# A change to a kernel

A Trainium2 kernel in raw Bass for eight cores. Each change is traced through the code before it is run; then its result is given, and at the end why.

## The inputs

From the reference program:

~~~python
kernel_name = 'mk_seq_postln_d1_jaxref_2048_489fbf'
def setup_inputs(seed: int = 0):
    np.random.seed(seed)
    _w = jnp.asarray
    def _L0_attn_setup():
        import jax, jax.numpy as jnp
        import numpy as np
        B, S, H = (4, 2048, 2048)
        key = jax.random.key(seed)
        k1, k2, k3 = jax.random.split(key, 3)
        xav_qkv = float(np.sqrt(6.0 / (H + 3 * H)))
        xav_out = float(np.sqrt(6.0 / (H + H)))
        return {'hidden_states': jax.random.normal(k1, (B, S, H), dtype=jnp.float32), 'w_qkv': jax.random.uniform(k2, (3 * H, H), minval=-xav_qkv, maxval=xav_qkv, dtype=jnp.float32), 'b_qkv': jnp.zeros((3 * H,), dtype=jnp.float32), 'w_out': jax.random.uniform(k3, (H, H), minval=-xav_out, maxval=xav_out, dtype=jnp.float32), 'b_out': jnp.zeros((H,), dtype=jnp.float32)}
    _L0_attn_in = _L0_attn_setup()
    def _L0_ffn_setup():
        import jax, jax.numpy as jnp
        import numpy as np
        B, S, D, H = (8, 4096, 2048, 5120)
        def ternarize_weight(w):
            abs_mean = jnp.maximum(jnp.mean(jnp.abs(w)), 1e-05)
            thr = 0.7 * abs_mean
            one = jnp.ones((), dtype=w.dtype)
            q = jnp.where(w > thr, one, jnp.where(w < -thr, -one, jnp.zeros((), dtype=w.dtype)))
            return w + jax.lax.stop_gradient(q * abs_mean - w)
        key = jax.random.key(seed)
        k1, k2, k3 = jax.random.split(key, 3)
        x = jax.random.normal(k1, (B, S, D), dtype=jnp.float32)
        w_fc = jax.random.normal(k2, (H, D), dtype=jnp.float32) / np.sqrt(D).astype(np.float32)
        w_proj = jax.random.normal(k3, (D, H), dtype=jnp.float32) / np.sqrt(H).astype(np.float32)
        return {'x': x, 'w_fc': w_fc, 'w_proj': w_proj}
    _L0_ffn_in = _L0_ffn_setup()
    _d = {
        "L0_attn_hidden_states": _L0_attn_in["hidden_states"],
        "L0_attn_w_qkv": _L0_attn_in["w_qkv"],
        "L0_attn_b_qkv": _L0_attn_in["b_qkv"],
        "L0_attn_w_out": _L0_attn_in["w_out"],
        "L0_attn_b_out": _L0_attn_in["b_out"],
        "L0_ffn_w_fc": _L0_ffn_in["w_fc"],
        "L0_ffn_w_proj": _L0_ffn_in["w_proj"],
    }
    _x0 = _d["L0_attn_hidden_states"]
    _d["L0_attn_hidden_states"] = jax.random.normal(jax.random.fold_in(jax.random.key(seed), 1), (8, 2048, 2048), dtype=_x0.dtype)
    del _x0
    return _d
~~~

## The kernel

This version passes the check below. Parts that the changes do not touch are left out, as marked.

~~~python
import contextlib
import numpy as np
import concourse.bass as bass
import concourse.mybir as mybir
from concourse.bass_utils import run_bass_kernel_spmd
F32 = mybir.dt.float32
BF16 = mybir.dt.bfloat16
FP16 = mybir.dt.float16
FP8 = mybir.dt.float8e4
AL = mybir.AluOpType
AF = mybir.ActivationFunctionType
AX = mybir.AxisListType
KB = 1024
ENGINES = ("sync", "gpsimd", "scalar", "vector", "tensor")
ENGSEM = {"vector": "sV", "scalar": "sA", "gpsimd": "sG", "tensor": "sP"}
ORDER = (1, 6, 7, 5, 2, 3, 4)
BANK = {1: 0, 2: 0, 6: 1, 5: 1, 3: 1, 7: 2, 4: 2}
OPENS = (1, 6, 7)
SLICED = (1, 2, 4, 5, 7, 6, 3)
# ... lines 20 to 24 left out
class Prog:
    def __init__(self, nc):
        self.nc = nc
        self.queue = {e: [] for e in ENGINES}
        self.total = {}
    def op(self, eng, fn, waits=(), mark=True):
        tok = None
        waits = list(waits)
        if mark:
            sem = ENGSEM[eng]
            n = self.total.get(sem, 0)
            if eng != "tensor" and n > 1:
                waits.append((sem, n - 1))
            self.total[sem] = n + 1
            tok = (sem, n + 1)
        self.queue[eng].append((fn, [t for t in waits if t is not None],
                                (tok[0], 1) if mark else None))
        return tok
    def dma(self, eng, out, in_, sem, waits=()):
        self.total[sem] = self.total.get(sem, 0) + 16
        self.queue[eng].append((lambda e: e.dma_start(out=out, in_=in_),
                                [t for t in waits if t is not None], (sem, 16)))
        return (sem, self.total[sem])
    def finalize(self):
        nc = self.nc
        handles = {}
        with contextlib.ExitStack() as stack:
            for name in self.total:
# ... lines 53 to 71 left out
def build_core():
# ... lines 73 to 93 left out
    y1s = scratch("y1s", [2, 7, 128, 8192])
# ... lines 95 to 102 left out
    def region(name, off, size):
        assert off + size <= AREA, (name, off)
        ap = nc.alloc_sbuf_tensor_at(name, [128, size // 2], BF16, offset=base + off).ap()
        regions.append((off, size, ap))
    def at(off, n, dt, of=None):
        size = 4 if dt == F32 else 1 if dt == FP8 else 2
        for r_off, r_size, ap in regions:
            if of is not None and of != r_off:
                continue
            if r_off <= off and off + n * size <= r_off + r_size:
                part = ap[:, (off - r_off) // 2:(off - r_off + n * size) // 2]
                return part if dt == BF16 else part.bitcast(dt)
        raise AssertionError((off, n))
# ... lines 116 to 132 left out
    RM0 = 192 * KB
# ... lines 134 to 138 left out
    for k in range(2):
        region("cp%d" % k, SRCP0 + 8 * KB * k, 8 * KB)
    region("sums", SUM0, 8 * KB)
    region("stg", STG0, 16 * KB)
    region("rm", RM0, 12 * KB)
    pb = [nc.alloc_psum_tensor("pb%d" % i, [128, 512], F32).ap() for i in range(8)]
    P = Prog(nc)
    P.op("gpsimd", lambda e: e.memset(idn, 0.0))
    t_idn = P.op("gpsimd", lambda e: e.affine_select(
        out=idn, in_=idn, compare_op=AL.not_equal, fill=1.0, base=0,
        pattern=[[-1, 128]], channel_multiplier=1), waits=[("sG", P.total["sG"])])
# ... lines 150 to 161 left out
    def stage_store(i, n, outs_ins, waits, held=()):
        toks = None
        for out, in_ in outs_ins:
            toks = P.dma("gpsimd", out, in_, "dG%d" % i, waits=waits)
        for k in range(i, i + n):
            stage_free[k] = [toks] + list(held)
        return toks
    def all_stages():
        return [t for free in stage_free for t in free]
    def engines_now():
        return [(x, P.total[x]) for x in ("sV", "sA", "sG")]
    ready = {}
    done = set()
    def stored(key, tok):
        have = ready.setdefault(key, {})
        have[tok[0]] = max(have.get(tok[0], 0), tok[1])
    def when(key):
        assert key in done, key
        return list(ready[key].items())
    sums = [at(SUM0 + 2 * KB * i, 512, F32) for i in range(4)]
    sum_half = [at(SUM0 + KB * i, 256, F32) for i in range(4)]
    def stage_place(kind, width, hi_dt, key, store_aps, parts=2):
        def place(p):
            i, free = stage_take()
            raw = STG0 + 2 * KB * i
            if kind == "A":
                vh = at(raw, 1024, hi_dt).rearrange("p (a h c) -> p a h c", a=parts, h=2)[:, :, 0, :]
                vl = at(raw, 1024, BF16).rearrange("p (a h c) -> p a h c", a=parts, h=2)[:, :, 1, :]
            else:
                vh = at(raw, 2 * width, hi_dt)[:, 0:width]
                vl = at(raw, 2 * width, BF16)[:, width:2 * width]
            def commit(t):
                stored(key, stage_store(i, 1, store_aps(p, at(raw, 2 * width, BF16)), [t]))
            return vh, vl, free, commit
        return place
    def pieces(src, toks, kind, place, buf, split=False):
        (s11, s12, s21, s22), (t11, t12, t21, t22) = src, toks
# ... lines 199 to 250 left out
    def run_all(gen):
        try:
            while True:
                next(gen)
        except StopIteration as e:
            return e.value
    def to_b(dst, kt):
        def aps(p, sl):
            return [(dst[p - 1, :, kt * 1024:(kt + 1) * 1024], sl)]
        return aps
    def to_a_tokens(dst, kt):
        def aps(p, sl):
            return [(dst[:, p - 1, :, kt * 512:(kt + 1) * 512].rearrange("q p c -> p q c"),
                     sl.rearrange("p (q c) -> p q c", q=2))]
        return aps
    def to_a_rows(dst, kt):
        def aps(p, sl):
            return [(dst[:, p - 1, :, kt * 256:(kt + 1) * 256].rearrange("j p c -> p j c"),
                     sl.rearrange("p (j c) -> p j c", j=4))]
        return aps
    srcp = [at(SRCP0 + 8 * KB * i, 2048, F32) for i in range(2)] + [at(RM0 + 4 * KB, 2048, F32)]
    srcp_free = [[], []]
    srcp_pos = [0]
    class Task:
# ... lines 275 to 279 left out
        def load(self):
# ... lines 281 to 289 left out
        def start(self):
            self.load()
# ... lines 292 to 296 left out
    def task_step():
        t = tasks[0]
        if t.gen is None:
            t.start()
            if len(tasks) > 1 and tasks[1].loaded is None and (
                    tasks[1].src_wait is None or tasks[1].src_wait in done):
                if srcp_free[srcp_pos[0]] is not None:
                    tasks[1].load()
# ... lines 305 to 319 left out
    def ensure(key):
        while key not in done:
            assert tasks, key
            task_step()
    def prep_body(kind, key, store_aps):
        def body(i, tok):
            t = yield from pieces(blocks_of(i), [tok] * 4, kind,
                                  stage_place(kind, 512, BF16, key, store_aps), sums)
            return [t, (ENGSEM["scalar"], P.total["sA"])]
        return body
    def prep_task(kind, src, key, store_aps, last, eng="gpsimd"):
        return Task([key] if last else [], src, prep_body(kind, key, store_aps), load_eng=eng)
    def x_tasks():
        return [prep_task("B", xt_in[1, kt], ("x", 1), to_b(xs, kt), kt == 7) for kt in range(8)]
    def wo_tasks(ob):
        return [prep_task("B", wo_in[ob, kt], ("wo", ob), to_b(wos[ob], kt), kt == 7)
                for kt in range(8)]
    def abs_task(src, c, key):
# ... lines 338 to 343 left out
        return Task([key] if key else [], src, body)
    abs_tok = [None]
    misc_free = [[], []]
    thr_tok = [None, None]
    def tern_stats(w):
# ... lines 349 to 351 left out
        def part2():
            t1 = P.op("tensor", lambda e: e.matmul(
                pb[7][:, 0:1], ones, col(CABS + w), start=True, stop=True),
                waits=[t, t_const] + misc_free[1])
            t2 = P.op("vector", lambda e: e.tensor_scalar(
                col(CMEAN + w), pb[7][:, 0:1], INV_N, EPS, op0=AL.mult, op1=AL.max), waits=[t1])
            misc_free[1] = [t2]
            P.op("vector", lambda e: e.tensor_single_scalar(
                col(CTHR + w), col(CMEAN + w), 0.7, op=AL.mult), waits=[t2])
            t3 = P.op("vector", lambda e: e.tensor_single_scalar(
                col(CNTHR + w), col(CMEAN + w), -0.7, op=AL.mult), waits=[t2])
            thr_tok[w] = t3
            if w == 1:
                t4 = P.op("vector", lambda e: e.tensor_tensor(
                    col(CS), col(CMEAN), col(CMEAN), op=AL.mult), waits=[t2])
                t5 = P.op("vector", lambda e: e.tensor_tensor(
                    col(CS), col(CS), col(CMEAN + 1), op=AL.mult), waits=[t4])
                thr_tok[1] = t5
        later(2, part2)
    def tern_task(w, src, key, kind, dst_q, last):
        def body(i, tok):
            a, fa = stage_take()
            q = at(STG0 + 2 * KB * a, 2048, FP8)
# ... lines 375 to 379 left out
            s = at(STG0 + 2 * KB * b, 2048, FP8)
# ... lines 381 to 394 left out
            stored(key, stage_store(a, 1, [(dst_q[0], q.rearrange("p (r c) -> p r c", r=4))], [t2], [t5]))
            stored(key, stage_store(b, 1, [(dst_q[1], s.rearrange("p (r c) -> p r c", r=4))], [t5]))
            yield 6.0
            return [t2]
        return Task([key] if last else [], src, body)
    def tern_fc(quad, kg):
        d = fcs[quad][:, :, kg * 512:(kg + 1) * 512]
        return tern_task(0, wfc_in[quad, kg], ("fc", quad), "A",
                         (d[0:4].rearrange("r p c -> p r c"), d[4:8].rearrange("r p c -> p r c")),
                         kg == 3)
    def tern_pr(db, kt):
        d = prs[db][:, :, kt * 512:(kt + 1) * 512]
        return tern_task(1, wpr_in[db, kt], ("pr", db), "B",
# ... lines 408 to 411 left out
    def later(n, fn):
        deferred.append((unit_no[0] + n, fn))
# ... lines 414 to 419 left out
    rm = [at(RM0, 1024, F32), at(RM0 + 4 * KB, 1024, F32)]
    racc = at(RM0 + 8 * KB, 1024, F32)
# ... lines 422 to 426 left out
    def softmax_task(qb, kt):
        def body(i, tok):
# ... lines 429 to 438 left out
            else:
                g = P.op("gpsimd", lambda e: e.tensor_tensor(
                    racc, racc, e0[:, 0:1024], op=AL.add), waits=[t, ("sG", P.total["sG"])])
# ... lines 442 to 445 left out
            t2 = yield from pieces((c[0], c[2], c[1], c[3]), [t] * 4, "A", stage_place(
                "A", 512, FP16, ("e", qb), to_a_tokens(es[qb], kt)), sums)
            if kt == 7:
                later(3, lambda: row_sums(qb, g))
            return [t2, g, (ENGSEM["scalar"], P.total["sA"])]
        return Task([("e", qb)] if kt == 7 else [], ss[qb, kt], body, src_wait=("s", qb))
    def row_sums(qb, g):
        t = None
        for c in range(8):
            t = P.op("tensor", lambda e, c=c: e.matmul(
                pb[6][:, c:c + 1], racc[:, 128 * c:128 * (c + 1)], ones[:, 0:1],
                start=True, stop=True), waits=([g] + misc_free[0]) if c == 0 else (),
                mark=(c == 7))
        racc_free[0] = [t]
        t2 = P.op("vector", lambda e: e.reciprocal(col(RINV + 8 * qb, 8), pb[6][:, 0:8]), waits=[t])
        misc_free[0] = [t2]
        rinv_tok[qb] = t2
        done.add(("rinv", qb))
    def max_part1(qb):
        t = None
        for c in range(8):
            b = 6 + c // 4
            t = P.op("tensor", lambda e, c=c, b=b: e.transpose(
                pb[b][:, 128 * (c % 4):128 * (c % 4 + 1)], rm[qb][:, 128 * c:128 * (c + 1)], idn),
                waits=[rm_tok[qb], t_idn] + misc_free[b - 6], mark=(c % 4 == 3))
            if c % 4 == 3:
                m = P.op("vector", lambda e, b=b, c=c: e.tensor_reduce(
                    col(MCOL + 4 * (b - 6), 4), pb[b].rearrange("p (c k) -> p c k", c=4),
                    axis=AX.X, op=AL.max), waits=[t])
                misc_free[b - 6] = [m]
        for c in range(8):
            m = P.op("vector", lambda e, c=c: e.tensor_single_scalar(
                racc[:, 128 * c:128 * (c + 1)], idn, col(MCOL + c), op=AL.mult),
                waits=[m, t_idn] + racc_free[0] if c == 0 else ())
        later(2, lambda: max_part2(qb, m, t))
    def max_part2(qb, m, tp):
        toks = []
        for b in (6, 7):
            t = P.op("tensor", lambda e, b=b: e.matmul(
                pb[b], ones, racc[:, 512 * (b - 6):512 * (b - 5)], start=True, stop=True),
                waits=[m, t_const] + misc_free[b - 6])
            t2 = P.op("scalar", lambda e, b=b: e.copy(
                rm[qb][:, 512 * (b - 6):512 * (b - 5)], pb[b]), waits=[t, tp])
            misc_free[b - 6] = [t2]
            toks.append(t2)
        racc_free[0] = [t]
        mb_tok[qb] = toks
        n = sum(1 for x in tasks if x.loaded is not None)
        tasks[n:n] = [softmax_task(qb, kt) for kt in range(8)]
    bslots16 = {p: B0 + 16 * KB * i for i, p in enumerate(ORDER)}
    srce = [[at(SRCE0 + 8 * KB * g + 2 * KB * i, 512, F32) for i in range(4)] for g in range(2)]
    srce_all = [at(SRCE0 + 8 * KB * g, 2048, F32) for g in range(2)]
    srce_free = [[], []]
    bank_ok = {}
    state = [dict(), dict()]
    def cadd(p, g, tok, c, bias):
        s = state[g]
        x, y, w = pb[3 * g], pb[3 * g + 1], pb[3 * g + 2]
# ... lines 504 to 510 left out
        if p == 1:
            s["t1"] = P.op("scalar", lambda e: e.copy(c[1], x), waits=[tok] + srce_free[g])
            bank_ok[(g, 0)] = [s["t1"]]
        elif p == 6:
            s["u2"] = add3(c[2], y, b1, c[1], [tok, s["t1"]] + srce_free[g])
            bank_ok[(g, 1)] = [s["u2"]]
        elif p == 7:
            s["p7"] = tok
        elif p == 5:
            t = add3(c[3], y, b1, c[1], [tok])
            bank_ok[(g, 1)] = [t]
            s["c22"] = P.op("vector", lambda e: e.tensor_tensor(c[3], w, c[3], op=AL.add),
                            waits=[t, s["p7"]])
            bank_ok[(g, 2)] = [s["c22"]]
        elif p == 3:
            s["c12"] = add3(c[1], y, b0, c[1], [tok])
            bank_ok[(g, 1)] = [s["c12"]]
        elif p == 4:
            s["c21"] = P.op("vector", lambda e: e.tensor_tensor(c[2], w, c[2], op=AL.add),
                            waits=[tok])
            bank_ok[(g, 2)] = [s["c21"]]
    def c11_copy(g, tok, c, bias):
        s = state[g]
        if bias:
            s["c11"] = P.op("scalar", lambda e: e.activation(
                c[0], pb[3 * g], AF.Identity, bias=bias[0]), waits=[tok, t_bqkv])
        else:
            s["c11"] = P.op("scalar", lambda e: e.copy(c[0], pb[3 * g]), waits=[tok])
        bank_ok[(g, 0)] = [s["c11"]]
    def to_operand(kind, key, place, bias_of=None):
        def run(p, g, tok):
# ... lines 542 to 544 left out
            if p == 2:
                c11_copy(g, tok, c, bias)
            if p == 4:
                s = state[g]
                toks = [s["c11"], s["c12"], s["c21"], s["c22"]]
                o = (0, 1, 2, 3) if kind == "B" else (0, 2, 1, 3)
                t = run_all(pieces([c[i] for i in o], [toks[i] for i in o], kind,
                                   stage_place(kind, 512, BF16, key, place(g)), sums))
                srce_free[g] = [t, (ENGSEM["scalar"], P.total["sA"])]
        return run
    def to_scores(qb, kt_of, first):
        def run(p, g, tok):
            c = srce[g]
            cadd(p, g, tok, c, None)
            if p == 2:
                c11_copy(g, tok, c, None)
            if p == 4:
                s = state[g]
                a = srce_all[g]
                toks = [s["c11"], s["c12"], s["c21"], s["c22"]]
                t = P.dma("gpsimd", ss[qb, kt_of(g)], a, "dS%d" % g, waits=toks)
                stored(("s", qb), t)
                if first and g == 0:
                    m = P.op("vector", lambda e: e.tensor_tensor(
                        rm[qb], a[:, 0:1024], a[:, 1024:2048], op=AL.max), waits=toks + rm_guard)
                else:
                    m = P.op("vector", lambda e: e.tensor_tensor(
                        rm[qb], rm[qb], a[:, 0:1024], op=AL.max), waits=toks + [rm_tok[qb]])
# ... lines 573 to 577 left out
    yt = [[at(SRCP0 + 4 * KB * (2 * g + i), 1024, F32) for i in range(2)] for g in range(2)]
    yt_free = [[[], []], [[], []]]
    bout_t = at(SUM0 + 4 * KB, 1024, F32)
# ... lines 581 to 585 left out
    def row_scale(rt, rs, nmr):
# ... lines 587 to 591 left out
        t = P.op("vector", lambda e: e.scalar_tensor_tensor(
            col(nmr + rt), col(MV), -1.0, col(rs + rt), op0=AL.mult, op1=AL.mult), waits=[t])
# ... lines 594 to 599 left out
    def to_rows(tile_of, scale_of, c_waits, finish):
        def run(p, g, tok):
# ... lines 602 to 604 left out
            def fold(i, j, ap, t):
                y = tile_of(g, i, j)
                return P.op("vector", lambda e: e.scalar_tensor_tensor(
                    y, ap, scale_of(g, i), y, op0=AL.mult, op1=AL.add), waits=[t] + c_waits(g, i))
            if p == 2:
                t = fold(0, 0, pb[3 * g], tok)
                bank_ok[(g, 0)] = [t]
# ... lines 612 to 621 left out
    def out_step(qb, qh, ob):
        loaded = {}
        got = {}
        def begin():
            if qh == 0 and qb == 0:
                bout_tok[0] = P.dma("gpsimd", bout_t, bout_in[:, ob * 1024:(ob + 1) * 1024], "dD",
                                    waits=bout_free[0])
            for g in range(2):
                for i in range(2):
                    r0 = rows_of(qb, i, 2 * qh + g)
# ... lines 632 to 634 left out
        def begin2():
            for g in range(2):
                for i in range(2):
                    loaded[(g, i)] = P.op("vector", lambda e, g=g, i=i: e.tensor_tensor(
                        yt[g][i], yt[g][i], bout_t, op=AL.add),
                        waits=[loaded[(g, i)], bout_tok[0]])
            bout_free[0] = [loaded[(1, 1)]]
        def finish(g, i, j, t):
            jt = 2 * qh + g
            rt = qb * 8 + i * 4 + jt
            stats(rt, 2 * ob + j, yt[g][i][:, 512 * j:512 * (j + 1)], t)
            got[(g, i)] = got.get((g, i), 0) + 1
            if got[(g, i)] == 2:
                r0 = rows_of(qb, i, jt)
                t = P.dma("gpsimd", yraw[r0:r0 + 128, ob * 1024:(ob + 1) * 1024], yt[g][i],
                          "dW%d%d" % (g, i), waits=[t])
                yt_free[g][i] = [t, bn_tok[rt]]
                stored(("y", qb, qh), t)
                if ob == 1:
                    ln1_tok[rt] = row_scale(rt, RS1, NMR1)
                    if (g, i) == (1, 1):
                        done.add(("y", qb, qh))
                        later(2, lambda: add_y1t(qb, qh))
        run = to_rows(lambda g, i, j: yt[g][i][:, 512 * j:512 * (j + 1)], lambda g, i: col(RINV + qb * 8 + i * 4 + 2 * qh + g),
# ... lines 659 to 674 stand in the diff
        v = yin[i].rearrange("p (r i c) -> p r i c", r=4, i=2)
        for r in range(4):
            r0 = rows_of(sb, r // 2, 2 * qh + r % 2)
            src = yraw[r0:r0 + 128, :].rearrange("p (i c) -> p i c", i=2)[
                :, :, 128 * kt:128 * kt + 128]
            y["tok"] = P.dma("sync", v[:, r], src, "dI%d" % i,
                             waits=(yin_free[i] + when(("y", sb, qh))) if r == 0 else ())
    def y1t_norm(y):
        t = yin[y["slot"]]
        for r in range(4):
            rt = y["sb"] * 8 + (r // 2) * 4 + 2 * y["qh"] + r % 2
            y["ok"] = P.op("scalar", lambda e, r=r, rt=rt: e.activation(
                t[:, 256 * r:256 * (r + 1)], t[:, 256 * r:256 * (r + 1)], AF.Identity,
                bias=col(NMR1 + rt), scale=col(RS1 + rt)), waits=[y["tok"], ln1_tok[rt]])
    def y1t_turn(y):
        sb, qh, kt = y["sb"], y["qh"], y["kt"]
        key = ("y1", sb)
        v = yin[y["slot"]].rearrange("p (r i c) -> p r i c", r=4, i=2)
        pt = None
        for i in range(2):
            for r in range(4):
# ... lines 696 to 727 stand in the diff
                task_step()
    def to_hidden(sb, quad):
        def run(p, g, tok):
            c = srce[g]
# ... lines 732 to 742 stand in the diff
                act(1, "c12")
            elif p == 4:
                act(2, "c21")
                t = run_all(pieces([c[0], c[2], c[1], c[3]],
                                   [s["c11"], s["c21"], s["c12"], s["c22"]], "A", stage_place(
                                       "A", 512, BF16, ("h", sb),
                                       to_a_rows(hs[sb], 2 * quad + g), 4), sums))
                srce_free[g] = [t, (ENGSEM["scalar"], P.total["sA"])]
        return run
    SRCE2 = 162 * KB
    zt_off = [178 * KB + 2 * KB * k for k in range(7)] + [140 * KB]
    zt_free = [[[] for _ in range(4)] for _ in range(2)]
    a2_off = (192 * KB, 152 * KB, 120 * KB)
    B2_AT = [10 * KB * k for k in range(12)] + [142 * KB, 130 * KB]
    def ffn2_step(sb, jt):
        loaded = {}
        got = [0, 0]
        def begin():
            for i in range(2):
                r0 = rows_of(sb, i, jt)
                for k in range(4):
                    loaded[(i, k)] = P.dma("gpsimd", zt[i][k], yraw[r0:r0 + 128, 512 * k:512 * (k + 1)],
                                           "dZ%d%d" % (i, k), waits=zt_free[i][k])
        def begin2():
# ... lines 767 to 800 left out
    srce2 = [[at(SRCE2 + 8 * KB * g + 2 * KB * k, 512, F32) for k in range(4)] for g in range(2)]
    zt = [[at(zt_off[4 * i + k], 512, F32) for k in range(4)] for i in range(2)]
    b2 = {(p, d): at(B2_AT[2 * i + d], 10240, FP8) for i, p in enumerate(ORDER) for d in range(2)}
    a2 = [at(a2_off[k], 5120, BF16) for k in range(3)]
    regions[:] = main_regions
    steps = []
    def full_a(slot, g, kt, hl, dt=BF16):
        return at(slot, 4096, dt)[:, kt * 512 + hl * 256 + g * 128:kt * 512 + hl * 256 + g * 128 + 128]
    def full_b(slot, kt, hl, dt=BF16):
        return at(slot, 8192, dt)[:, kt * 1024 + hl * 512:kt * 1024 + hl * 512 + 512]
    def step(kind, akey, asrc, bkey, bsrc, run, begin=None, begin2=None, budget=0.0, y1t=0,
             ahi=BF16, bhi=BF16, after=None):
        steps.append(dict(kind=kind, akey=akey, asrc=asrc, bkey=bkey, bsrc=bsrc, run=run,
                          begin=begin, begin2=begin2, budget=budget, y1t=y1t, ahi=ahi, bhi=bhi, after=after))
    def bias_cols(quad):
        return lambda g: (bqkv[:, 4 * quad + g:4 * quad + g + 1],
                          bqkv[:, 4 * quad + 2 + g:4 * quad + 2 + g + 1])
    for qb in range(2):
        for sb in range(2):
            for qh in range(2):
                last = (sb, qh) == (1, 1)
                def after(qb=qb):
                    done.add(("s", qb))
                    later(3, lambda: max_part1(qb))
                step("full", ("k", sb), lambda p, sb=sb, qh=qh: ks[sb, qh, p - 1], ("q", qb),
                     lambda p, qb=qb: qs[qb, p - 1],
                     to_scores(qb, lambda g, sb=sb, qh=qh: sb * 4 + qh * 2 + g, (sb, qh) == (0, 0)),
                     budget=6.0, after=after if last else None)
    for ob in range(2):
        for sb in range(2):
            for qh in range(2):
                last = (sb, qh) == (1, 1)
                step("full", ("v", sb), lambda p, sb=sb, qh=qh: vs[sb, qh, p - 1], ("wo", ob),
                     lambda p, ob=ob: wos[ob, p - 1],
                     to_operand("B", ("u", ob),
                                lambda g, ob=ob, sb=sb, qh=qh: to_b(us[ob], sb * 4 + qh * 2 + g)),
                     budget=6.0, after=(lambda ob=ob: done.add(("u", ob))) if last else None)
    for ob in range(2):
        for qb in range(2):
            for qh in range(2):
                begin, begin2, run = out_step(qb, qh, ob)
                step("full", ("e", qb), lambda p, qb=qb, qh=qh: es[qb, qh, p - 1], ("u", ob),
                     lambda p, ob=ob: us[ob, p - 1], run, begin=begin, begin2=begin2,
                     budget=0.0, y1t=1.4 if ob else 0, ahi=FP16)
# ... lines 845 to 851 stand in the diff
        for jt in range(4):
            begin, begin2, run = ffn2_step(sb, jt)
            step("pr", ("h", sb), lambda p, sb=sb, jt=jt: hs[sb, jt, p - 1], ("pr", 1),
                 lambda p: None, run, begin=begin, begin2=begin2)
    n_abs = [(wfc_in[q, k], 4 * q + k) for q in range(10) for k in range(4)] + \
        [(wpr_in[d, k], 40 + 20 * d + k) for d in range(2) for k in range(20)]
    def abs_group(w):
        return [abs_task(src, c, ("abs", w) if c == 40 * w + 39 else None)
                for src, c in n_abs[40 * w:40 * w + 40]]
    def stats_task(w):
        def body(i, tok):
            tern_stats(w)
            yield 0.5
            return []
        return Task([], None, body)
    background = [(t, 7.6) for t in x_tasks()]
    background += [(t, 1.5) for t in abs_group(0)] + [(stats_task(0), 0.0)]
    background += [(t, 7.6) for t in wo_tasks(0)]
    background += [(t, 1.5) for t in abs_group(1)] + [(stats_task(1), 0.0)]
    background += [(t, 7.6) for t in wo_tasks(1)]
    background += [(tern_fc(q, k), 6.0) for q in range(10) for k in range(4)]
    groups = [(sb, quad, g) for sb in range(2) for quad in range(12) for g in range(2)]
    cell_at = [[A0 + 2 * KB * i for i in range(7)],
               [A0 + 14 * KB + 2 * KB * i for i in range(5)] + [RM0, RM0 + 2 * KB]]
    acell = [{p: at(cell_at[j][i], 1024, BF16) for i, p in enumerate(SLICED)} for j in range(2)]
# ... lines 877 to 881 left out
    def weight_gen(n, i, tok):
# ... lines 883 to 888 left out
        return pieces(src, [tok] * 4, "A", place, sum_tiles("A", src, sums[0]), split=True)
    def tokens_gen(kt, i, tok, buf, free):
        def place(p):
            slot = bslots16[p]
            def commit(t):
                bpiece[(p, kt)] = t
            return full_b(slot, kt, 0), full_b(slot, kt, 1), free, commit
        src = blocks_of(i)
        return pieces(src, [tok] * 4, "B", place, buf)
# ... lines 898 to 900 left out
    for n in range(4 * len(groups) // 2):
        spare = min(spare + (4.5 if n % 2 else 3.0), 12.0)
        mine = []
        while background and spare > 0 and n > 2:
            t, cost = background.pop(0)
            spare -= cost
            mine.append(t)
        per_unit.append(mine)
        order += [("t", t) for t in mine if t.src is not None]
        if n + 2 < 2 * len(groups):
            order.append(("w", n + 2))
    loaded_raw = []
    def raw_ahead(k):
        while len(loaded_raw) < min(k, len(order)):
            kind, x = order[len(loaded_raw)]
            src = xt_in[0, x] if kind == "x" else x.src if kind == "t" else None
            if kind == "w":
                sb, quad, g = groups[x // 2]
                src = wqkv_in[quad, g, x % 2]
            i = len(loaded_raw) % 3
            loaded_raw.append((i, P.dma("sync", srcp[i], src, "dR%d" % i, waits=raw_free[i])))
# ... lines 922 to 927 left out
    def raw_done(i, toks):
        raw_free[i] = toks
        raw_ahead(next_raw[0] + 2)
    def last_ops():
        return [("sV", P.total["sV"]), ("sA", P.total["sA"])]
    set_free = [[], []]
    raw_ahead(3)
    for kind, x in order[:10]:
        i, tok = raw_next()
        if kind == "x":
            run_all(tokens_gen(x, i, tok, srce[x % 2], set_free[x % 2]))
            set_free[x % 2] = last_ops()
        else:
            run_all(weight_gen(x, i, tok))
# ... lines 942 to 944 left out
    def load_half(src, key, p, half, tok):
        t = P.dma("sync", at(bslots16[p] + 8 * KB * half, 4096, BF16),
                  src[:, 4096 * half:4096 * (half + 1)], "d%s%d" % ("BH"[half], p),
                  waits=[tok] + when(key))
# ... lines 949 to 951 left out
    def run_pending():
        while pending:
            c, toks, kind, key, aps, end = pending.pop(0)
            o = (0, 1, 2, 3) if kind == "B" else (0, 2, 1, 3)
            src = [c[0][i] for i in o]
            t = run_all(pieces(src, [toks[i] for i in o], kind, stage_place(kind, 512, BF16, key, aps),
                               sum_tiles(kind, src, sums[1])))
            srce_free[c[1]] = [t, ("sA", P.total["sA"])]
            if end:
                done.add(key)
    for n in range(2 * len(groups)):
        unit_no[0] = n - 2 * len(groups)
        run_deferred()
        sb, quad, g = groups[n // 2]
        half = n % 2
        for p in SLICED:
            ops = []
            slot = bslots16[p]
            for k in range(4):
# ... lines 971 to 974 left out
                if k == 0:
                    w.append(cell_ok[(n, p)])
                    if half == 0:
                        w += bank_of_free.get(p, [])
                ops += [(ah, full_b(slot, kt, 0), w), (ah, full_b(slot, kt, 1), ()),
                        (al, full_b(slot, kt, 0), ())]
            for k, (lhs, rhs, w) in enumerate(ops):
                t = P.op("tensor", lambda e, lhs=lhs, rhs=rhs, p=p, go=(half == 0 and k == 0),
                         end=(half == 1 and k == 11): e.matmul(
                             pb[p - 1], lhs, rhs, start=go, stop=end, skip_group_check=True),
                         waits=w, mark=(k == 11))
            used[(n, p)] = t
        if sb == 0 and quad == 11 and g == 1:
# ... lines 988 to 993 left out
        for t in per_unit[n]:
            i, tok = raw_next() if t.src is not None else (None, None)
            free = run_all(t.body(i, tok))
# ... lines 997 to 1004 left out
        if half == 0:
            if gen:
                run_all(gen)
# ... lines 1008 to 1013 left out
        b0 = bqkv[:, 4 * quad + g:4 * quad + g + 1]
        b1 = bqkv[:, 4 * quad + 2 + g:4 * quad + 3 + g]
        def add(out, p, b, x, waits):
            if b is None:
                return P.op("vector", lambda e: e.tensor_tensor(out, pb[p - 1], x, op=AL.add),
                            waits=[u[p]] + waits)
            return P.op("vector", lambda e: e.scalar_tensor_tensor(
                out, pb[p - 1], b, x, op0=AL.add, op1=AL.add), waits=[u[p], t_bqkv] + waits)
        t1 = P.op("scalar", lambda e, c=c: e.copy(c[1], pb[0]), waits=[u[1]] + free)
# ... lines 1023 to 1025 left out
        c11 = add(c[0], 2, b0, c[1], [t1] + free)
        bank_of_free[2] = [c11]
# ... lines 1028 to 1039 left out
        if gen:
            run_all(gen)
# ... lines 1042 to 1044 left out
        kq = quad % 4
        if quad < 4:
            kind, key, aps = "B", ("q", sb), to_b(qs[sb], 2 * kq + g)
        elif quad < 8:
            kind, key, aps = "A", ("k", sb), to_a_tokens(ks[sb], 2 * kq + g)
        else:
            kind, key, aps = "A", ("v", sb), to_a_tokens(vs[sb], 2 * kq + g)
        pending.append(((c, cs), (c11, c12, c21, c22), kind, key, aps, kq == 3 and g == 1))
    run_pending()
    pe_end = ("sP", P.total["sP"])
    for g in range(2):
        for b in range(3):
            bank_ok[(g, b)] = bank_of_free[3 * g + b + 1]
    misc_free[0] = list(bank_of_free[7])
    srcp_free[:] = raw_free[:2]
    rm_guard[:] = raw_free[2] + [pe_end]
    racc_free[0] = raw_free[2] + [pe_end]
    tasks.extend(t for t, _ in background)
    late = []
    late_credit = [0.0]
    def late_loads():
        for t in late[:2]:
            i = srcp_pos[0]
            if t.loaded is None and srcp_free[i] is not None:
                srcp_pos[0] ^= 1
                t.loaded = (i, P.dma("sync", srcp[i], t.src, "dT%d" % i, waits=srcp_free[i]),
                            unit_no[0])
                srcp_free[i] = None
    def late_step():
        late_loads()
        t = late.pop(0)
        i, tok, _ = t.loaded
# ... lines 1077 to 1083 stand in the diff
        while late and us > 0 and late_credit[0] > 0 and unit_no[0] - late[0].loaded[2] >= 3:
            late_credit[0] -= 6.0
            late_step()
    units = [(i, n) for i in range(len(steps)) for n in range(7)]
    cell_free = [[used[(2 * len(groups) - 2, SLICED[-1])]] for _ in range(3)]
    cell_free += [[pe_end] for _ in range(3)]
    chunks = []
    ring = ring2 = 0
    for u, (i, n) in enumerate(units):
        s = steps[i]
        p = ORDER[n]
        if s["kind"] == "full":
            ring = (ring + ring % 2) % 6
            chunks.append((u, 0, [ring, ring + 1], A0 + 4 * KB * ring, 4096, 0, 3))
            ring = (ring + 2) % 6
        elif s["kind"] == "fc":
            chunks.append((u, 0, [ring], A0 + 4 * KB * ring, 2048, 0, 6))
            ring = (ring + 1) % 6
        else:
            k = 6 + ring2 % 3
            ring2 += 1
            chunks.append((u, 0, [k], k - 6, 5120, 0, 3))
    cell_free += [[] for _ in range(3)]
    cell_busy = [False] * 8 + [True]
    chunk_of = {}
    for x in chunks:
        chunk_of.setdefault(x[0], []).append(x)
    next_chunk = [0]
    chunk_tok = {}
    def load_chunks(u):
        while next_chunk[0] < len(chunks):
            cu, c, cells, off, n, part, look = chunks[next_chunk[0]]
            if cu > u + look or any(cell_busy[k] for k in cells):
# ... lines 1117 to 1123 left out
            src = s["asrc"](ORDER[m])
            waits = [t for k in cells for t in cell_free[k]] + when(s["akey"])
            chunk_tok[(cu, c)] = P.dma(
                "sync", a2[off] if s["kind"] == "pr" else at(off, n, FP8 if s["kind"] == "fc" else BF16),
# ... lines 1128 to 1132 left out
    b_free = {p: [used[(2 * len(groups) - 1, p)]] for p in ORDER}
    def load_b(i, p):
        s = steps[i]
        ensure_any(s["bkey"])
        b_tok[p] = [P.dma("sync", at(bslots16[p], 8192, BF16), s["bsrc"](p), "dB%d" % p,
                          waits=b_free.get(p, []) + when(s["bkey"]))]
    def load_b2(k, waits):
        p, d = ORDER[k // 2], k % 2
        b_tok[(p, d)] = [P.dma("sync", b2[(p, d)], prs[d, TERN_B[p]], "dP%d" % k,
                               waits=waits + when(("pr", d)))]
    def product(u):
        i, n = units[u]
        s = steps[i]
        p = ORDER[n]
        opens = p in OPENS
        toks = [None, None]
        parts = chunk_of[u]
        for x in parts:
            _, c, cells, off, width, part, _ = x
            for g in range(2):
# ... lines 1153 to 1160 left out
                elif s["kind"] == "fc":
                    bo = bslots16[p]
                    for kt in range(8):
                        a = at(off, 2048, FP8)[:, kt * 256 + g * 128:kt * 256 + g * 128 + 128]
                        ops += [(a, full_b(bo, kt, 0, s["bhi"])), (a, full_b(bo, kt, 1))]
                else:
                    for kt in range(20):
                        b = b2[(p, g)][:, kt * 512:(kt + 1) * 512]
                        for hl in range(2):
                            o = kt * 256 + hl * 128
                            ops.append((a2[off][:, o:o + 128], b))
                for k, (lhs, rhs) in enumerate(ops):
# ... lines 1173 to 1175 left out
                    if k == 0:
                        waits = [chunk_tok[(u, c)]]
                        if c == 0:
                            waits += b_tok[(p, g) if s["kind"] == "pr" else p]
                            waits += bank_ok.get((g, BANK[p]), [])
                    t = P.op("tensor", lambda e, lhs=lhs, rhs=rhs, bank=bank,
                             go=(first and opens), end=(end and x is parts[-1]): e.matmul(
                                 pb[bank], lhs, rhs, start=go, stop=end, skip_group_check=True),
                             waits=waits, mark=end)
                    if end:
                        toks[g] = t
            for k in cells:
                cell_free[k] = [toks[1]]
                cell_busy[k] = False
        return p, toks
    y1t_due = [0.0]
    load_chunks(0)
    for p in ORDER:
        first = bpiece[(p, 0)]
        load_half(qs[0, p - 1], ("q", 0), p, 1, used[(2 * len(groups) - 1, p)])
        b_tok[p] = [first, bpiece[(p, 7)]]
    for u in range(len(units)):
        i, n = units[u]
        s = steps[i]
        unit_no[0] = u
        run_deferred()
        if s["kind"] == "pr" and n == 0 and steps[i - 1]["kind"] == "fc":
            for g in range(2):
                srce[g] = srce2[g]
        if n == 0 and s["kind"] == "fc" and steps[i - 1]["kind"] == "full":
            for g in range(2):
                srcp_free[g] = yt_free[g][0] + yt_free[g][1]
            late.extend([tern_pr(d, k) for d in range(2) for k in range(20)])
# ... lines 1209 to 1215 stand in the diff
            assert not tasks
            now = engines_now()
# ... lines 1218 to 1231 stand in the diff
            elif n < 6:
                for k in range(14):
                    if (10 * k + 9) // 16 == n:
                        load_b2(k, [toks[1]])
        if p == 4:
            finish_begun()
        for g in range(2):
            s["run"](p, g, toks[g])
        if n == 6 and s["after"]:
            s["after"]()
        if n == 0 and s["begin"]:
            s["begin"]()
        if n == 2 and s["begin2"]:
            s["begin2"]()
        if nxt is not None and nxt["kind"] == "pr" and s["kind"] == "fc" and n == 6:
            tail = [toks[1]] + engines_now() + all_stages() + cell_free[7]
            for k in range(14):
                if (10 * k + 9) // 16 >= 6:
                    load_b2(k, tail if k >= 12 else [toks[1]])
            cell_free[8] = [toks[1]]
            cell_busy[8] = False
            for k in range(4):
                zt_free[0][k] = tail
                zt_free[1][k] = tail
            for g in range(2):
# ... lines 1257 to 1263 stand in the diff
            y1t_due[0] += s["y1t"]
            if y1t_due[0] >= 1:
                y1t_due[0] -= 1
                pump_y1t(1)
        if u + 1 < len(units):
            load_chunks(u + 1)
    finals = [("dO%d%d" % (i, k), P.total["dO%d%d" % (i, k)]) for i in range(2) for k in range(4)]
    P.op("sync", lambda e: e.nop(), waits=finals, mark=False)
    P.finalize()
    return nc
_NC_CACHE = []
def kernel(L0_attn_hidden_states, L0_attn_w_qkv, L0_attn_b_qkv, L0_attn_w_out,
           L0_attn_b_out, L0_ffn_w_fc, L0_ffn_w_proj):
    x = np.asarray(L0_attn_hidden_states, dtype=np.float32)
    wqkv = np.asarray(L0_attn_w_qkv, dtype=np.float32)
    bqkv = np.asarray(L0_attn_b_qkv, dtype=np.float32)
    wout = np.asarray(L0_attn_w_out, dtype=np.float32)
    bout = np.asarray(L0_attn_b_out, dtype=np.float32)
    wfc = np.asarray(L0_ffn_w_fc, dtype=np.float32)
    wproj = np.asarray(L0_ffn_w_proj, dtype=np.float32)
    def rows_left(w, quads):
        v = w.reshape(quads, 2, 256, 2, 4, 2, 128).transpose(0, 4, 6, 1, 3, 5, 2)
        return np.ascontiguousarray(v).reshape(quads, 4, 128, 2048)
    def rows_right(w, quads):
# ... lines 1288 to 1292 left out
    shared = dict(
# ... lines 1294 to 1300 left out
    if not _NC_CACHE:
        _NC_CACHE.append(build_core())
    nc = _NC_CACHE[0]
    in_maps = [dict(shared, x=np.ascontiguousarray(x[i]), xt=tokens(x[i])) for i in range(8)]
    res = run_bass_kernel_spmd(nc, in_maps, core_ids=list(range(8)))
    return np.stack([np.asarray(res.results[i]["out"]) for i in range(8)], axis=0)
~~~

## The check

Each version is built for the chip and then run in the instruction-level simulator with its race detector on. The run must end, and the outputs must be finite and agree with the reference within bounds. A version can fail by a data race, a semaphore race, a deadlock, NaN or inf, wrong values, a read of memory that it has not written, or a refusal by the build. The simulator fills memory that was never written with NaN and refuses most reads of bytes that still belong to an earlier tile.

## Change 1, to the kernel above

~~~diff
--- before.py
+++ after.py
@@ -659,16 +659,14 @@
                       lambda g, i: [loaded[(g, i)], rinv_tok[qb]], finish)
         return begin, begin2, run
     bout_free = [[]]
-    yin = [at(RM0 + 4 * KB * i, 1024, F32) for i in range(2)]
-    ycp = [at(RM0 + 8 * KB + 2 * KB * i, 512, F32) for i in range(2)]
-    yin_free = [[], []]
-    ycp_free = [[]]
+    yin = [at(RM0 + 4 * KB * i, 1024, F32) for i in range(3)]
+    yin_free = [[], [], []]
     y1t_queue = []
     y1t_no = [0]
-    y1t_at = {"load": None, "norm": None}
+    y1t_line = [None, None, None]
     def add_y1t(sb, qh):
         for kt in range(8):
-            y1t_queue.append(dict(sb=sb, qh=qh, kt=kt, slot=y1t_no[0] % 2))
+            y1t_queue.append(dict(sb=sb, qh=qh, kt=kt, slot=y1t_no[0] % 3))
             y1t_no[0] += 1
     def y1t_load(y):
         sb, qh, kt, i = y["sb"], y["qh"], y["kt"], y["slot"]
@@ -696,32 +694,33 @@
                 pt = P.op("tensor", lambda e, i=i, r=r: e.transpose(
                     pb[6 + i][:, 128 * r:128 * (r + 1)], v[:, r, i, :], idn),
                     waits=([y["ok"], t_idn] + misc_free[i]) if r == 0 else (), mark=(r == 3))
-            cp = P.op("scalar", lambda e, i=i: e.copy(ycp[i], pb[6 + i]),
-                      waits=[pt] + ycp_free[0])
-            misc_free[i] = [cp]
-        yin_free[y["slot"]] = [pt]
-        c = [ycp[0][:, 0:256], ycp[0][:, 256:512], ycp[1][:, 0:256], ycp[1][:, 256:512]]
+        c01 = yin[y["slot"]][:, 0:256]
+        cp = P.op("scalar", lambda e: e.copy(c01, pb[6][:, 256:512]), waits=[pt])
+        c = [pb[6][:, 0:256], c01, pb[7][:, 0:256], pb[7][:, 256:512]]
         def aps(p, sl):
             d = y1s[sb, p - 1, :, kt * 1024:(kt + 1) * 1024].rearrange("p (h c) -> p h c", h=2)
             return [(d[:, :, 256 * qh:256 * qh + 256], sl.rearrange("p (h c) -> p h c", h=2))]
-        x = run_all(pieces(c, [cp] * 4, "B", stage_place("B", 256, FP16, key, aps), sum_half))
-        ycp_free[0] = [x, (ENGSEM["scalar"], P.total["sA"])]
+        x = run_all(pieces(c, [pt, cp, pt, pt], "B", stage_place("B", 256, FP16, key, aps), sum_half))
+        for i in range(2):
+            misc_free[i] = [x, (ENGSEM["scalar"], P.total["sA"])]
+        yin_free[y["slot"]] = [x]
         if qh == 1 and kt == 7:
             done.add(key)
     def pump_y1t(n):
         for _ in range(n):
-            if y1t_at["norm"]:
-                y1t_turn(y1t_at["norm"])
-            y1t_at["norm"] = None
+            if y1t_line[2]:
+                y1t_turn(y1t_line[2])
             nxt = y1t_queue.pop(0) if y1t_queue else None
             if nxt:
                 y1t_load(nxt)
-            if y1t_at["load"]:
-                y1t_norm(y1t_at["load"])
-            y1t_at["norm"], y1t_at["load"] = y1t_at["load"], nxt
+            if y1t_line[1]:
+                y1t_norm(y1t_line[1])
+            y1t_line[:] = [nxt, y1t_line[0], y1t_line[1]]
+    def y1t_left():
+        return bool(y1t_queue) or any(y1t_line)
     def ensure_any(key):
         while key not in done:
-            if y1t_queue or y1t_at["load"] or y1t_at["norm"]:
+            if y1t_left():
                 pump_y1t(1)
             else:
                 assert tasks, key
@@ -732,11 +731,12 @@
             s = state[g]
             cadd(p, g, tok, c, None)
             def act(i, name):
-                s[name] = P.op("vector", lambda e: e.scalar_tensor_tensor(
-                    c[i], c[i], 0.0, c[i], op0=AL.max, op1=AL.mult), waits=[s[name]])
+                t = P.op("scalar", lambda e: e.activation(c[i], c[i], AF.Relu), waits=[s[name]])
+                s[name] = P.op("scalar", lambda e: e.activation(c[i], c[i], AF.Square), waits=[t])
             if p == 2:
-                c11_copy(g, tok, c, None)
-                act(0, "c11")
+                t = P.op("scalar", lambda e: e.activation(c[0], pb[3 * g], AF.Relu), waits=[tok])
+                bank_ok[(g, 0)] = [t]
+                s["c11"] = P.op("scalar", lambda e: e.activation(c[0], c[0], AF.Square), waits=[t])
             elif p == 5:
                 act(3, "c22")
             elif p == 3:
@@ -845,7 +845,7 @@
     for sb in range(2):
         for quad in range(10):
             step("fc", ("fc", quad), lambda p, quad=quad: fcs[quad, TERN_A[p]], ("y1", sb),
-                 lambda p, sb=sb: y1s[sb, p - 1], to_hidden(sb, quad), budget=2.4, y1t=0.5 if sb == 0 else 0,
+                 lambda p, sb=sb: y1s[sb, p - 1], to_hidden(sb, quad), budget=2.6, y1t=0.5 if sb == 0 else 0,
                  bhi=FP16,
                  after=(lambda sb=sb: done.add(("h", sb))) if quad == 9 else None)
     for sb in range(2):
@@ -1077,7 +1077,6 @@
         srcp_free[i] = run_all(t.body(i, tok))
         for k in t.keys:
             done.add(k)
-        late_loads()
     def late_pump(us):
         late_loads()
         late_credit[0] = min(late_credit[0] + us, 12.0)
@@ -1209,7 +1208,7 @@
         if n == 0 and s["kind"] == "fc" and steps[i + 1]["kind"] == "pr":
             while late:
                 late_step()
-            cell_free[6] = yin_free[0] + yin_free[1] + ycp_free[0]
+            cell_free[6] = yin_free[0] + yin_free[1] + yin_free[2]
             cell_free[7] = srcp_free[0] + srcp_free[1]
         load_chunks(u)
         if n == 0 and s["akey"][0] == "e" and steps[i - 1]["akey"][0] == "v":
@@ -1218,14 +1217,13 @@
             bout_free[0] = now
             for g in range(2):
                 yt_free[g] = [now, now]
-            yin_free[:] = [now, now]
-            ycp_free[0] = now
+            yin_free[:] = [now, now, now]
         p, toks = product(u)
         b_free[p] = [toks[1]]
         nxt = steps[i + 1] if i + 1 < len(steps) else None
         if nxt is not None and nxt["bkey"] != s["bkey"]:
             if nxt["kind"] == "fc" and s["kind"] == "full":
-                for q in ORDER[:4] if n == 3 else ORDER[n:n + 1] if n > 3 else ():
+                for q in ORDER[:6] if n == 5 else ORDER[n:n + 1] if n > 5 else ():
                     load_b(i + 1, q)
             elif nxt["kind"] != "pr":
                 load_b(i + 1, p)
@@ -1257,7 +1255,7 @@
                 srce_free[g] = tail
         if s["kind"] == "fc":
             changing = s["bkey"] != steps[i + 1]["bkey"] or (s["bkey"] != steps[i - 1]["bkey"] and n < 4)
-            late_pump(0.0 if changing else s["budget"])
+            late_pump(0.0 if changing or y1t_left() else s["budget"])
         elif s["kind"] == "full":
             pump(s["budget"])
         if s["kind"] != "pr":
~~~

### Trace

1. The diff, hunk by hunk.
- Hunk 1: `yin` grows to three slots of 4 KiB at `RM0`, `RM0 + 4 KB`, `RM0 + 8 KB`; `ycp` and `ycp_free` go; `slot` becomes `% 3`, so semaphore `dI2` is new.
- Hunk 2: `y1t_turn` drops the two full copies out of `pb[6]`, `pb[7]`; `pieces` reads PSUM directly, plus `c01` in SBUF; `misc_free` and `yin_free` get new tokens; `pump_y1t` becomes a three-place line; `y1t_left` is new.
- Hunk 3: `act` moves to ScalarE as Relu then Square; `c11` is read from `pb[3 * g]` by Relu.
- Hunk 4: the `fc` budget goes from 2.4 to 2.6.
- Hunk 5: the trailing `late_loads()` in `late_step` goes.
- Hunk 6: `cell_free[6]` takes `yin_free[2]`.
- Hunk 7: `yin_free` is reset with three entries; the first `fc` B loads move from `n == 3` to `n == 5`.
- Hunk 8: `late_pump` gets 0.0 while `y1t_left()`.

2. Space. `yin[2]` covers 200 to 204 KiB, the end of `region("rm", RM0, 12 * KB)`, the same bytes as both old `ycp` tiles and as `racc`. The first load into it waits on `now`, as `ycp_free[0]` did. `row_sums` reads `racc` on TensorE, and its reader `reciprocal` on VectorE carries the order if it is issued before `now`.

3. The line by hand, items y0, y1, y2, y3 in slots 0, 1, 2, 0. Pump 1 loads y0. Pump 2 loads y1. Pump 3 loads y2 and norms y0. Pump 4 turns y0, then loads y3 into slot 0 with `waits=yin_free[0]`, just set to `[x]` by that turn. At the end, with `nxt` None, the line drains in three more pumps and `any(y1t_line)` turns false. Every load follows the turn of the slot's previous tenant in code order.

4. Does `c01` overwrite data the transposes still read? `c01` is columns 0:256 of the slot, which are `v[:, 0, :, :]`, read by transposes (i=0, r=0) and (i=1, r=0). `cp` is outside the `i` loop and has `waits=[pt]`, the token of (i=1, r=3). The Trainium skill, "PSUM — Partial Sum Buffer", states that matmuls start and complete in program order, so all eight transposes are complete. That wait also orders `cp` after `y1t_norm` through `y["ok"]`.

5. Two PSUM inputs in one VectorE instruction? The blocks are s11 = `pb[6][:, 0:256]`, s12 = `c01`, s21 and s22 both in `pb[7]`. For kind "B" the Strassen pieces pair s12 with s22, s21 with s11, s11 with s22, s11 with s12, s21 with s22. Three of these pairs have both members in PSUM if formed directly. With `BANK` and `ORDER`, bank 0 accumulates products 1 and 2 and bank 1 accumulates 6, 5, 3, with `u2 = y + c[1]`, which is the Winograd form, not the classic one. There the B sums are T1 = B12 − B11, T2 = B22 − T1, T3 = B22 − B12, T4 = B21 − T2. With B12 in SBUF each has one PSUM input: T1 (SBUF, PSUM), T2 (PSUM, SBUF sum), T3 (PSUM, SBUF), T4 (PSUM, SBUF sum). The body of `pieces` is left out; in the form the printed accumulation implies, the single copy of `c01` is what makes the operands legal.

6. Two engines in one PSUM bank. The same page of the Trainium skill states that ScalarE and VectorE on the same bank and quadrant at once collide, reads against reads included. After `pt`, ScalarE runs `cp`, reading `pb[6][:, 256:512]` on all 128 partitions. The tokens given to `pieces` are `[pt, cp, pt, pt]`: s11, in the same bank 6, is released by `pt` alone, and s21 and s22, in bank 7, likewise. Any VectorE instruction that reads s11 without being ordered after `cp`, by a wait of its own or through other instructions, can overlap the copy. A sum of s11 and s12 waits on `cp`, which closes that one pair.

7. The rest of `pieces` on PSUM. Its callers free the sources with `[t, (ENGSEM["scalar"], P.total["sA"])]`, a VectorE-side token and the ScalarE total, so both engines read the source blocks inside `pieces`. B11 and B22 are themselves products' operands and are split into `vh`, `vl` parts. Until now every source was in SBUF (`ycp`, `srce`, `srcp`), where two engines may read together, so the tokens carry only data readiness. The diff leaves `pieces` untouched. ScalarE reading s11 after `cp` in its queue while VectorE forms B12 − B11 from bank 6, or ScalarE reading s22 while VectorE reads s22 or s21 in bank 7, has no printed wait between them. Which engine takes which block is in the left-out lines; the printed tokens give no bank-level order.

8. Release of the slot. `yin_free` is now `[x]` only, without the ScalarE total that the old `ycp_free[0]` held. `cp` writes the slot and `pieces` reads `c01`. The next DMA into it is safe only if `x` follows every reader of s12, ScalarE included. B12 enters only sums in the form of step 5, so this is a smaller risk. `misc_free[i] = [x, sA total]` covers both engines before the next transposes into banks 6 and 7.

9. Relu and Square. max(c,0)·c equals relu(c)², so the values agree. Each `Square` has `waits=[t]`. At p = 2, the Relu writes `c[0]` with `waits=[tok]` and sits behind the p = 1 copy on ScalarE, which waited on `srce_free[g]`, the position the old `c11_copy` had. At p = 3, `add3(c[1], y, b0, c[1])` precedes `act(1, "c12")`, which waits on `s["c12"]`; earlier VectorE readers of `c[1]` precede it on that queue. ScalarE reads bank `3g` while VectorE reads `3g+1`, `3g+2`: different banks.

10. `late_loads()` removed. In `while late: late_step()`, each step starts with `late_loads()`, and the previous step has restored `srcp_free[i]`, so the popped task is loaded. In `late_pump`, `late[0].loaded[2]` is read only while credit remains. Credit is capped at 12 with 6 per step: at most two steps, both loaded by `late[:2]` at entry; after the second the credit is at most 0 and the index is not reached. After one step `late[0]` is the second loaded task.

11. B loads at `n == 5`: `ORDER[:6]` then `ORDER[6:7]` give all seven, each waiting on `b_free[p]` of its last product. `cell_free[6]` covers all of 192 to 204 KiB, of which `a2[0]` uses 10 KiB.

12. Weighing. The line, the budget, the activations and the loads close. What stays open is the move of `pieces` onto PSUM: ScalarE's `cp` and VectorE's reads share bank 6 under tokens that order only data, and both engines work on banks 6 and 7 inside an unchanged `pieces`. First in rank is a PSUM bank conflict in the first `y1t_turn`; second, a refusal for two PSUM inputs if `pieces` pairs blocks otherwise; third, the slot release by `x` alone. The forecast is a data race, with a fair chance of a pass if the hidden waits happen to serialise the two engines.

Verdict before the run: it fails with a data race (chance of passing: 36 in 100).

### Result

The version failed with a data race.

~~~text
PsumBankConflict: PSUM bank conflict (core 0): DVE READ(pb6) and the earlier Activation READ(pb6) both use PSUM bank 6, partitions 0-31, and nothing orders them: the earlier instruction is Activation instruction #1690 and engine DVE is only synchronized with Activation instructions through #1689.
Prior Instruction I-11267 : ACT Activation out=[dt.float16@stg_56_set:[[8192, 128], [1, 256]]] in=[dt.float32@pb6_set:[[512, 128], [1, 256]], 0, 1, 0] func=ActivationFunctionType.Copy  update:S[sA]++1
Current Instruction I-23157 : DVE TensorTensor out=[dt.float32@sums_55_set:[[2048, 128], [1, 256]]] in=[dt.float32@rm_57_set:[[3072, 128], [1, 256]], dt.float32@pb6_set:[[512, 128], [1, 256]]] op=AluOpType.subtract  update:S[sV]++1
~~~

## Trying a fix

Step 7 found it. Activation #1690 (I-11267), copying s11 = `pb[6][:, 0:256]` to fp16 staging, is unordered against DVE I-23157, subtracting `c01` and s11 in bank 6; DVE's wait ends at #1689, likely `cp`. Both banks must leave PSUM through one engine, into the transposed slot, released after both engines.

~~~diff
--- before.py
+++ after.py
@@ -695,14 +695,15 @@
                     pb[6 + i][:, 128 * r:128 * (r + 1)], v[:, r, i, :], idn),
                     waits=([y["ok"], t_idn] + misc_free[i]) if r == 0 else (), mark=(r == 3))
-        c01 = yin[y["slot"]][:, 0:256]
-        cp = P.op("scalar", lambda e: e.copy(c01, pb[6][:, 256:512]), waits=[pt])
-        c = [pb[6][:, 0:256], c01, pb[7][:, 0:256], pb[7][:, 256:512]]
+        flat = yin[y["slot"]]
+        for i in range(2):
+            cp = P.op("scalar", lambda e, i=i: e.copy(flat[:, 512 * i:512 * (i + 1)], pb[6 + i]),
+                      waits=[pt] + yin_free[y["slot"]])
+            misc_free[i] = [cp]
+        c = [flat[:, 256 * k:256 * (k + 1)] for k in range(4)]
         def aps(p, sl):
             d = y1s[sb, p - 1, :, kt * 1024:(kt + 1) * 1024].rearrange("p (h c) -> p h c", h=2)
             return [(d[:, :, 256 * qh:256 * qh + 256], sl.rearrange("p (h c) -> p h c", h=2))]
-        x = run_all(pieces(c, [pt, cp, pt, pt], "B", stage_place("B", 256, FP16, key, aps), sum_half))
-        for i in range(2):
-            misc_free[i] = [x, (ENGSEM["scalar"], P.total["sA"])]
-        yin_free[y["slot"]] = [x]
+        x = run_all(pieces(c, [cp] * 4, "B", stage_place("B", 256, FP16, key, aps), sum_half))
+        yin_free[y["slot"]] = [x, (ENGSEM["scalar"], P.total["sA"])]
         if qh == 1 and kt == 7:
             done.add(key)
~~~

Both copies wait for the last transpose, then fill the 1024-column slot exactly; `pieces` reads only SBUF, waiting for the second copy and so the first. `misc_free` follows each bank's only reader, and `yin_free` covers VectorE and ScalarE. The three-slot line stays, with no extra space. The risk is a fault later in the run that the bank conflict hid, in the Relu and Square path or the moved loads; by the code these appear ordered, so a pass is likely. Chance of passing: 85 in 100.

The patched version passed the check.

The passing run confirms that the patched program is free of the reported conflict; the patched version was not run on a chip. The patch cures the fault and gives up the direct PSUM reads in `pieces`: two copies of 512 columns replace one of 256. "Both banks must leave PSUM through one engine" is too strong: ordering the two engines' reads would also do. The copies' wait on `yin_free[y["slot"]]` repeats the slot's load wait.

## Why change 1 failed

The rule comes from the Trainium skill, "PSUM — Partial Sum Buffer": two engines may not access one bank and quadrant at once, reads against reads included. The tokens `[pt, cp, pt, pt]` say only when the data is ready. In the passing kernel the reads inside `pieces` fell on `ycp` in SBUF.

On a chip the fault does harm when the reads overlap: that page reports a `PSUM_COLLISION` error and mostly wrong data for colliding readers (not run here).

The trace in hindsight. Step 7 decided it. Steps 6 and 12 put `cp` first, but the reported ScalarE instruction is a float16 copy inside `pieces`.

Steps 5, 7 and 8 rested on the left-out body of `pieces`. The build accepted the kernel, and the reported subtraction has one PSUM input, as step 5 inferred. The release by `[x]` alone is absent from the patched version, which adds the `sA` total; whether it races was not tested alone. The changes in steps 3, 9, 10 and 11 remain in the patched version, which passes the check.

To carry over. When a change removes a PSUM-to-SBUF copy and passes PSUM slices to a helper written for SBUF sources, list which engines access each bank inside the helper. Data-ready tokens alone need not separate ScalarE and VectorE reads of one bank and quadrant; they must be ordered by a wait, directly or through other instructions, or be left to a single engine.
